# A change to a kernel

A Trainium2 kernel in raw Bass. Each change is traced through the code before it is run; then its result is given, and at the end why.

## The inputs

From the reference program:

~~~python
kernel_name = 'mk_gnn_preln_d4_gnn_r16_82a6d6'
~~~

The reference program's inputs, by name, type and shape:

~~~text
x: float32 [6250, 256]
src: int32 [106250]
dst: int32 [106250]
edge_attr_10: float32 [106250, 10]
edge_attr_4: float32 [106250, 4]
edge_weight: float32 [106250]
node_vec1: float32 [6250, 1]
L0_gnn_W_li0: float32 [64, 64]
L0_gnn_W_li1: float32 [64, 64]
L0_gnn_W_lm0: float32 [64, 64]
L0_gnn_W_lm1: float32 [64, 64]
L0_gnn_W_mlp1: float32 [10, 100]
L0_gnn_W_mlp2: float32 [100, 256]
L0_gnn_W_lo0: float32 [128, 64]
L0_gnn_W_lo1: float32 [128, 64]
L1_gnn_W: float32 [4, 256, 64]
L1_gnn_att: float32 [4, 128]
L2_gnn_w_nbr: float32 [256, 256]
L2_gnn_w_own: float32 [256, 256]
L2_gnn_bias: float32 [256]
L3_gnn_Wq: float32 [256, 256]
L3_gnn_bq: float32 [256]
L3_gnn_Wk: float32 [256, 256]
L3_gnn_bk: float32 [256]
L3_gnn_Wv: float32 [256, 256]
L3_gnn_bv: float32 [256]
L3_gnn_Wo: float32 [256, 256]
L3_gnn_bo: float32 [256]
L3_gnn_W1: float32 [256, 512]
L3_gnn_b1: float32 [512]
L3_gnn_W2: float32 [512, 256]
L3_gnn_b2: float32 [256]
L3_gnn_bn1_g: float32 [256]
L3_gnn_bn1_b: float32 [256]
L3_gnn_bn2_g: float32 [256]
L3_gnn_bn2_b: float32 [256]
~~~

## The kernel

This version passes the check below. Parts that the changes do not touch are left out, as marked.

~~~python
import math
import numpy as np
N = 6250
D = 256
E = 106250
P = 128
NT = 2 * math.ceil(N / P / 2)
NP = NT * P
FULL, REST = N // P, N % P
ET = math.ceil(E / P)
EPAD = ET * P
U, U2 = 8, 16
# ... lines 13 to 19 left out
MUL = 64
NBAS, NHID = 10, 100
# ... lines 22 to 24 left out
def build(nc, a, out):
# ... lines 26 to 32 left out
    ds = bass.ds
    def dram(name, shape, dt=F32):
        return nc.dram_tensor(name, shape, dt).ap()
    stages = []
    class Stage(ExitStack):
# ... lines 38 to 42 left out
        def sb(self, name, shape, dt=F32):
            return self.enter_context(nc.sbuf_tensor(name + self.tag, list(shape), dt))
# ... lines 45 to 51 left out
        def sem(self, name):
            handle = nc.alloc_semaphore(name + self.tag)
            self.sems.append(handle)
            return handle
        def __exit__(self, *exc):
            if self.sems and exc[0] is None:
# ... lines 58 to 60 left out
    def chain(eng, sem, base=0):
# ... lines 62 to 66 left out
        return link
    dst_pad, src_pad, w_pad = dram("dst_pad", [EPAD], I32), dram("src_pad", [EPAD], I32), dram("w_pad", [EPAD])
    a4_pad, a10_pad = dram("a4_pad", [EPAD * 4]), dram("a10_pad", [EPAD * NBAS])
# ... lines 70 to 76 stand in the diff
    rel_rows = dram("step_rel", [KP, P], BF16)
    turned3 = dram("turned3", [2, P, NP])
    base0, x1, x3 = dram("base0", [NP, D]), dram("x1", [NP, D]), dram("x3", [NP, D])
    top = Stage()
    with top:
# ... lines 82 to 92 left out
        rstd, shift = top.sb("rstd", [P, NT]), top.sb("shift", [P, NT])
# ... lines 94 to 135 left out
        def adder(dve, acc, pM, R, s_m, s_acc, node):
            def do(k, j):
# ... lines 138 to 140 left out
                nc.vector.tensor_tensor(at, at, pM[j % R][:, :], ALU.add).then_inc(s_acc, 1)
            return do
        def edge_attention(H, tab, whole, W, node_sc, slope, zero_to, loops):
# ... lines 144 to 148 left out
            with Stage() as se:
                G = se.sb("G", [P, 2 * C, W])
                pS = se.enter_context(nc.psum_tensor("pS" + se.tag, [P, SLOTS * 512], F32))
# ... lines 152 to 175 left out
                s_R, s_f, s_bt, s_al, s_msg, s_m, s_out, s_rs, s_v, s_z, s_rows = (
                    se.sem(n) for n in ("s_R", "s_f", "s_bt", "s_al", "s_msg", "s_m", "s_out", "s_rs", "s_v", "s_z", "s_rows"))
# ... lines 178 to 198 left out
                with nc.Block() as block:
# ... lines 200 to 235 left out
                    def _(dve):
# ... lines 237 to 330 left out
                        def rescale(b_):
# ... lines 332 to 335 left out
                            row = pS[:, ds(at[0], 1), 0:W]
# ... lines 337 to 386 left out
                    def _(act):
                        def copied(b_, j):
# ... lines 389 to 391 left out
                            nc.scalar.activation(tile(whole, to[j]), sum_of(of[j]), ACT.Copy).then_inc(s_out, 1)
# ... lines 393 to 395 left out
                        to, of = {}, {}
# ... lines 397 to 502 left out
        def edge_sum(u, rows, acc, hT, srcT, w_own, bias):
            with Stage() as se:
                G = se.sb("G", [P, RING, D])
                stepT = se.sb("stepT", [1, 2, KP], I32)
                R = 4
                one = [se.sb(f"one{j}", [P, P]) for j in range(R)]
                pM = [se.ps(f"pM{j}", [P, D]) for j in range(R)]
                pO = [se.ps(f"pO{j}", [P, D]) for j in range(2)]
                w_sb, b_sb = se.sb("w_sb", [P, 2, D]), se.sb("b_sb", [1, D])
                s_w, s_o = se.sem("s_w"), se.sem("s_o")
# ... lines 513 to 521 left out
                with nc.Block() as block:
# ... lines 523 to 529 left out
                    def _(dve):
# ... lines 531 to 535 left out
                        def add(k, j):
# ... lines 537 to 539 left out
                            nc.vector.tensor_tensor(at, at, pM[j % R][:, :], ALU.add).then_inc(s_acc, 1)
                            n = own_at(k)
                            if n is not None:
                                dve.wait_ge(s_o, n + 1)
                                dve.wait_ge(s_acc, added(k))
                                nc.vector.tensor_tensor(acc[:, n, :], acc[:, n, :], pO[n % 2][:, :], ALU.add).then_inc(s_acc, 1)
                        steps(dve, u, (AHEAD, load), (0, mark), (LAG, add))
                    @block.sync
                    def _(sp):
                        sp.dma_start(w_sb[:, :, :], w_own.rearrange("(c p) n -> p c n", p=P)).then_inc(s_w, 16)
                        sp.dma_start(b_sb[:, :], bias.rearrange("(a n) -> a n", a=1)).then_inc(s_w, 16)
# ... lines 551 to 555 left out
                    def _(pe):
                        pe.wait_ge(s_w, 32)
# ... lines 558 to 565 left out
                        def scatter(k, j):
# ... lines 567 to 573 left out
                            nc.tensor.matmul(pM[j % R][:, :], one[j % R][:, :], tile(G, slot[j]), start=True, stop=True).then_inc(s_m, 1)
                            n = own_at(k)
                            if n is not None:
                                freed(pe, s_acc, added(EVERY * (n - 1) - 1) + 1 if n >= 2 else 0)
                                nc.tensor.matmul(pO[n % 2][:, :], ones[0:1, :], b_sb[0:1, :], start=True, stop=False)
                                for c in range(2):
                                    ins = nc.tensor.matmul(pO[n % 2][:, :], hT[:, n, c * P:(c + 1) * P], w_sb[:, c, :], start=False, stop=(c == 1))
# ... lines 581 to 585 left out
            link(nc.vector.tensor_scalar(t, t, -0.5, 1.5, ALU.mult, ALU.add))
            link(nc.vector.tensor_tensor(r, r, t, ALU.mult))
        def tile(t, n):
# ... lines 589 to 595 stand in the diff
                yT = [st.sb(f"yT{j}", [P, D]) for j in range(NY)]
# ... lines 597 to 603 stand in the diff
                row = [st.sb(f"row{j}", [P, RW]) for j in range(2)]
                aux = [st.sb(f"aux{j}", [P, D]) for j in range(2)]
                s_w, s_y, s_t, s_yt, s_o, s_ae, s_de = (st.sem(n) for n in ("s_w", "s_y", "s_t", "s_yt", "s_o", "s_ae", "s_de"))
# ... lines 607 to 610 left out
                if beside is not None:
                    beside.begin(st)
                loads = []
                n_st = len(store)
                AH = 8 if beside is None else 12
                def turned_rows(n, j):
                    return yT[n % NY][:, :] if keep is None else tile(keep, n)
                with nc.Block() as block:
                    @block.sync
                    def _(sp):
# ... lines 621 to 623 left out
                        for dst, src in load(w_sb, b_sb):
                            loads.append(sp.dma_start(dst, src).then_inc(s_w, 16))
                        def out_rows(n, j):
                            for m in (0, 1) if n == 0 else (n + 1,):
                                if spill is not None and m < NT:
                                    sp.wait_ge(s_yt, m + 1)
                                    sp.dma_start(spill[:, :, m * P:(m + 1) * P].rearrange("c p e -> p c e"),
                                                 yT[m % NY][:, :].rearrange("p (c e) -> p c e", c=2)).then_inc(s_spill[m % NY], 16)
# ... lines 632 to 634 left out
                            for dst, src in store:
                                sp.dma_start(dst(n), src(row[j], aux[j])).then_inc(s_st[j], 16)
# ... lines 637 to 655 left out
                    def _(pool):
                        link = chain(pool, s_ln)
                        link(pool.memset(expo[:, :], -0.5))
                        def scales(g):
# ... lines 660 to 674 left out
                            pool.tensor_tensor(shift[:, at], mean[:, at], rstd[:, at], ALU.mult).then_inc(s_sh, 1)
                        for n in range(NT + GT):
                            if finish is not None and n < NT:
                                finish.second(pool, n)
                            if n >= GT and n % GT == 0:
                                scales(n // GT - 1)
                                if beside is not None:
                                    beside.rest(pool, n // GT - 2)
                    @block.scalar
                    def _(act):
                        if saved is not None:
                            act.dma_start(*saved).then_inc(s_sv, 16)
                        def norm(n, j):
                            if beside is not None:
                                beside.copies(act, n)
# ... lines 690 to 697 stand in the diff
                        def end(n, j):
                            act.wait_ge(s_o, n + 1)
                            freed(act, s_st[j], 8 * n_st * (n - j))
                            act_end(act, n, j, pO[j], row[j], aux[j]).then_inc(s_ae, 1)
                        for n in range(-AH - 6, NT + 2):
                            if finish is not None:
                                finish.scalar(act, n + AH + 6)
                            if 0 <= n < NT:
                                norm(n, n % 2)
                            if turn_on_act and 0 <= n - 1 < NT:
# ... lines 708 to 711 left out
                    def _(dve):
                        def statistics(n):
                            if finish is not None:
                                finish.ready(dve, n)
                            nc.vector.bn_stats(bn[:, n, :], tile(x_sb, n)).then_inc(s_bn, 1)
                        def turned(n, j):
# ... lines 718 to 722 left out
                            nc.vector.tensor_copy(turned_rows(n, j), pT[j][:, :]).then_inc(s_yt, 1)
                        def end(n, j):
                            dve.wait_ge(s_o, n + 1)
                            freed(dve, s_st[j], 8 * n_st * (n - j))
                            dve_end(dve, n, j, pO[j], row[j], aux[j], s_ae, b_sb).then_inc(s_de, 1)
                        if finish is not None:
                            finish.prepare(dve)
                        for n in range(-AH - 4, NT + 2):
                            if finish is not None:
                                finish.vector(dve, n + AH)
                            if 0 <= n + AH < NT:
                                statistics(n + AH)
                            if 0 <= n < NT:
                                if beside is not None:
                                    beside.lowest(dve, n)
                                if not turn_on_act:
                                    turned(n, n % 2)
                            if 0 <= n - 2 and dve_end is not None:
# ... lines 741 to 747 stand in the diff
                            for c in range(2):
                                ins = nc.tensor.transpose(pT[j][:, c * P:(c + 1) * P], y[j][:, c * P:(c + 1) * P], ident[:, :])
                            ins.then_inc(s_t, 1)
                        def multiply(n, j):
                            pe.wait_ge(s_yt, n + 1)
# ... lines 753 to 759 stand in the diff
                            ins.then_inc(s_o, 1)
                        if finish is not None:
                            finish.weights(pe)
                        for n in range(-AH - 5, NT + 1):
                            if finish is not None:
                                finish.tensor(pe, n + AH)
                            if 0 <= n < NT:
                                turn(n, n % 2)
                            if 0 <= n - 1:
                                multiply(n - 1, (n - 1) % 2)
        with Stage() as st0:
            a4S = st0.sb("a4S", [P, 4, KP])
            attr = st0.sb("attr", [P, NT])
            sc_f = st0.sb("sc_f", [P, NT])
            sc_m = st0.sb("sc_m", [P, NT])
# ... lines 775 to 789 stand in the diff
                    frow, trow = rowA[0:1, 0:ET], rowB[0:1, 0:ET]
                    kcol, tk, nk, nkc, base = (sx.sb(n, [P, KB]) for n in ("kcol", "tk", "nk", "nkc", "base"))
                    tki, nki = sx.sb("tki", [P, KB], I32), sx.sb("nki", [P, KB], I32)
                    slot, etile = sx.sb("slot", [P, 3, KB], I32), sx.sb("etile", [P, 2, KB], I32)
                    relK, dstK = sx.sb("relK", [P, KB, P]), sx.sb("dstK", [P, KB, P])
                    recK = sx.sb("recK", [P, KB, 5, P])
                    relH = sx.sb("relH", [P, KB, P], BF16)
                    many = dstK[0:1, :, :].rearrange("a b k -> a (b k)")
                    gdst, gsrc, gw = sx.sb("gdst", [P, KB, P], I32), sx.sb("gsrc", [P, KB, P], I32), sx.sb("gw", [P, KB, P])
                    g4 = [sx.sb(f"g4_{j}", [P, 4 * P]) for j in range(2)]
                    hiO = [sx.sb(f"hiO{z}", [P, HC, HI], BF16) for z in range(2)]
                    loO = [sx.sb(f"loO{z}", [P, HC, LO], BF16) for z in range(2)]
                    digits = sx.sb("digits", [P, LO, KP // LO])
                    lanes = sx.sb("lanes", [NG, 2, LO, HI, LO])
                    nodeG, nhG = sx.sb("nodeG", [NG, 2, LO]), sx.sb("nhG", [NG, 2, LO, NT])
                    col = sx.sb("col", [P, 3, KB])
                    deg, degt = sx.sb("deg", [P, NT]), sx.sb("degt", [P, NT])
                    pB = [sx.ps(f"pB{j}", [P, 512]) for j in range(2)]
                    pT = [sx.ps(f"pT{j}", [P, 512]) for j in range(4)]
                    pC, pZ = sx.ps("pC", [P, NT]), sx.ps("pZ", [P, 512])
# ... lines 810 to 816 stand in the diff
                    s_pc, s_deg, s_sq, s_col, s_cr, s_rr, s_join, s_jc, s_out, s_rec = (
                        sx.sem(n) for n in ("s_pc", "s_deg", "s_sq", "s_col", "s_cr", "s_rr", "s_join", "s_jc", "s_out", "s_rec"))
                    s_x, s_a = sx.sem("s_x"), sx.sem("s_a")
                    def rows_of(t):
                        return t.rearrange("(t q) -> t q", t=ET)
                    with nc.Block() as block:
                        @block.sync
                        def _(sp):
# ... lines 825 to 827 left out
                            for dst, src, w in ((dst_pad, a["dst"], 1), (src_pad, a["src"], 1), (w_pad, a["edge_weight"], 1),
                                                (a4_pad, a["edge_attr_4"].rearrange("e c -> (e c)"), 4),
                                                (a10_pad, a["edge_attr_10"].rearrange("e c -> (e c)"), NBAS)):
                                sp.dma_start(dst[0:E * w].rearrange("(a b) -> a b", a=50 * w),
                                             src.rearrange("(a b) -> a b", a=50 * w)).then_inc(s_pad, 16)
                            sp.wait_ge(s_zero, 3)
                            sp.dma_start(dst_pad[E:EPAD].rearrange("(a b) -> a b", a=1), padi[0:1, 0, 0:EPAD - E]).then_inc(s_pad, 16)
                            sp.dma_start(src_pad[E:EPAD].rearrange("(a b) -> a b", a=1), padi[0:1, 1, 0:EPAD - E]).then_inc(s_pad, 16)
# ... lines 836 to 847 stand in the diff
                                sp.dma_start(attr[:, 0:FULL], vec[0:FULL * P].rearrange("(t p) -> p t", p=P)).then_inc(s_a, 16)
                                sp.dma_start(attr[0:REST, FULL:FULL + 1], vec[FULL * P:N].rearrange("(p o) -> p o", o=1)).then_inc(s_a, 16)
                            sp.wait_ge(s_nd, 3)
                            with nc.allow_non_contiguous_dma(reason="896 step entries"):
                                sp.dma_start(node_i.rearrange("(b p) -> p b", p=P), nki[:, :]).then_inc(s_ndd, 16)
                                sp.dma_start(node_f.rearrange("(b p) -> p b", p=P), nkc[:, :]).then_inc(s_ndd, 16)
                                for q in range(3):
# ... lines 855 to 865 stand in the diff
                            with nc.allow_non_contiguous_dma(reason="896 step entries"):
                                sp.dma_start(nodeG[:, :, :], node_f.rearrange("(h g s) -> g h s", h=2, s=LO)).then_inc(s_ndr, 16)
                            sp.wait_ge(s_gw, 16 * KB)
                            sp.dma_start(x_sb[:, 0:FULL, :], a["x"][0:FULL * P, :].rearrange("(t p) c -> p t c", p=P)).then_inc(s_x, 16)
                            sp.wait_ge(s_zero, 6)
                            sp.dma_start(x_sb[0:REST, FULL, :], a["x"][FULL * P:N, :]).then_inc(s_x, 16)
                            sp.wait_ge(s_rel, KB + 1)
                            sp.dma_start(rel_rows.rearrange("(b p) e -> p b e", p=P), relH[:, :, :]).then_inc(s_rec, 16)
                            sp.wait_ge(s_out, 1)
                            sp.dma_start(rec.rearrange("(b p) w e -> p b w e", p=P), recK[:, :, :, :]).then_inc(s_rec, 16)
# ... lines 876 to 882 stand in the diff
                        def _(pool):
                            pool.iota(kcol[:, :], [[P, KB]], base=0, channel_multiplier=1,
                                      allow_small_or_imprecise_dtypes=True).then_inc(s_const, 1)
# ... lines 886 to 894 left out
                            pool.wait_ge(s_tk, 1)
# ... lines 896 to 908 left out
                                                        bass.IndirectOffsetOnAxis(ap=tki[:, b:b + 1], axis=0)).then_inc(s_g10[b % 2], 16)
                        @block.vector
                        def _(dve):
# ... lines 912 to 918 stand in the diff
                            nc.vector.memset(nodeR[0:1, 0:LAG], 0)
                            link = chain(dve, s_v)
# ... lines 921 to 932 left out
                            nc.vector.tensor_copy(tki[:, :], tk[:, :]).then_inc(s_tk, 1)
# ... lines 934 to 940 left out
                            nc.vector.tensor_scalar(etile[:, 0, :], tk[:, :], 1.0, None, ALU.add).then_inc(s_nd, 1)
                            nc.vector.tensor_scalar(etile[:, 1, :], etile[:, 1, :], RING - 1, None, ALU.bitwise_and).then_inc(s_nd, 1)
                            nc.vector.tensor_copy(nki[:, :], nkc[:, :]).then_inc(s_nd, 1)
# ... lines 944 to 974 left out
                            dve.wait_ge(s_ndr, 48)
# ... lines 976 to 1023 left out
                        def _(pe):
                            pe.wait_ge(s_zero, 7)
# ... lines 1026 to 1089 left out
                        def _(act):
# ... lines 1091 to 1122 left out
                                nc.scalar.activation(lanes[:, h, :, :, :].rearrange("g s i l -> g l s i"),
                                                     pT[h][0:NG, :].rearrange("g (l s i) -> g l s i", l=LO, s=LO), ACT.Copy).then_inc(s_ln, 1)
                            act.wait_ge(s_deg, 2)
# ... lines 1126 to 1131 stand in the diff
                                                   ALU.mult, ALU.add)
                    return nc.vector.scalar_tensor_tensor(
                        aux[:, MUL:D].rearrange("p (k m) -> p m k", m=3), pO[1][:, MUL:D].rearrange("p (m k) -> p m k", m=3),
                        sc_m[:, ds(n, 1)], xt[:, MUL:D].rearrange("p (k m) -> p m k", m=3), ALU.mult, ALU.add)
                class Parts:
                    def begin(self, st):
                        self.part = [st.sb(f"part{j}", [P, 3, NBAS, P], BF16) for j in range(KB)]
                        self.s_hi, self.s_rest, self.s_mid, self.s_low, self.s_r10 = (
                            st.sem(n) for n in ("s_hi", "s_rest", "s_mid", "s_low", "s_r10"))
                    def copies(self, act, n):
                        for b in range(5) if n == 0 else [n // 2 + 4] if n in (2, 4) else []:
                            nc.scalar.activation(self.part[b][:, 0, :, :], c10[b], ACT.Copy).then_inc(self.s_hi, 1)
                        b = (n - 8) // GT
                        if n % GT == 8 % GT and 0 <= b < KB:
                            act.wait_ge(self.s_rest, b + 1)
                            nc.scalar.activation(self.part[b][:, 1, :, :], c10[b], ACT.Copy).then_inc(self.s_mid, 1)
                    def rest(self, pool, b):
                        if 0 <= b < KB:
                            pool.wait_ge(self.s_hi, b + 1)
                            pool.tensor_tensor(c10[b], c10[b], self.part[b][:, 0, :, :], ALU.subtract).then_inc(self.s_rest, 1)
                    def lowest(self, dve, n):
                        b = (n - 10) // GT
                        if n % GT == 0 and 0 <= b < KB:
                            dve.wait_ge(self.s_mid, b + 1)
                            nc.vector.tensor_tensor(self.part[b][:, 2, :, :], c10[b], self.part[b][:, 1, :, :], ALU.subtract).then_inc(self.s_low, 1)
                    def stores(self, sp, n):
                        b = (n - 13) // GT
                        if n % GT == 3 and 0 <= b < KB:
                            sp.wait_ge(self.s_low, b + 1)
# ... lines 1161 to 1171 stand in the diff
                    NQ, GS, NZ = K // 4, 8, 3
                    G = se.sb("G", [P, GS, D])
                    KW = 96
                    w1, wr = se.sb("w1", [KW, NHID]), se.sb("wr", [KW, NHID])
# ... lines 1176 to 1185 left out
                    pM = [se.ps(f"pM{j}", [P, 2 * D]) for j in range(2)]
                    pI = se.ps("pI", [P, P])
                    s_w, s_z, s_c, s_i, s_y, s_v, s_p = (se.sem(n) for n in ("s_w", "s_z", "s_c", "s_i", "s_y", "s_v", "s_p"))
# ... lines 1189 to 1192 left out
                    s_zero, s_w9 = se.sem("s_zero"), se.sem("s_w9")
# ... lines 1194 to 1202 left out
                    with nc.Block() as block:
                        @block.sync
                        def _(sp):
                            sp.wait_ge(s_w9, 1)
                            for r in range(3):
                                for i in range(3):
                                    at = 32 * r + NBAS * i
                                    sp.dma_start(w1[at:at + NBAS, :], a["L0_gnn_W_mlp1"]).then_inc(s_w, 16)
                            for q, c in enumerate((0, 1, 3, 2)):
                                sp.dma_start(w2s[:, q * MUL:(q + 1) * MUL], a["L0_gnn_W_mlp2"][:, c * MUL:(c + 1) * MUL]).then_inc(s_w, 16)
                            for q in range(NQ):
# ... lines 1214 to 1216 left out
                                for r in range(3):
                                    sp.dma_start(a10T[q % 2][32 * r:32 * r + 3 * NBAS, :, :], rec10[4 * q:4 * q + 4, :, :].rearrange("s c e -> c s e")).then_inc(s_a[q % 2], 16)
                                if q == 0:
                                    sp.wait_ge(s_zero, 1)
# ... lines 1221 to 1224 left out
                        def _(pool):
                            def two(q):
                                pool.wait_ge(s_y, 4 * q + 4)
# ... lines 1228 to 1237 left out
                        def _(act):
                            def silu(q):
                                if 0 <= q < NQ:
                                    act.wait_ge(s_h, q + 1)
                                    freed(act, s_e, 4 * q - 4)
                                    nc.scalar.activation(hid[q % 2][:, :, :], pH[:, :, :], ACT.Silu, scale=1 / math.sqrt(NBAS)).then_inc(s_hs, 1)
                            def vectors(q, s):
                                if 0 <= q < NQ:
# ... lines 1246 to 1254 left out
                                    for m in range(3):
                                        to = slice(zi + 5 + m, ti + m + 1, ti - zi - 5)
                                        ins = nc.scalar.activation(zt[:, to, :], g[:, 0:m + 2:m + 1, :], ACT.Copy, scale=a4S[:, 1 + m, k:k + 1])
                                    ins.then_inc(s_y, 1)
# ... lines 1259 to 1266 left out
                        def _(dve):
                            nc.vector.memset(w1[:, :], 0.0).then_inc(s_w9, 1)
                            for j in range(2):
                                nc.vector.memset(a10T[j][:, :, :], 0.0).then_inc(s_w9, 1)
                            nc.vector.memset(zero[:, :], 0.0).then_inc(s_zero, 1)
                            nc.vector.memset(acc[:, 0:2 * CLEAR, :], 0.0).then_inc(s_z, 1)
                            nc.vector.tensor_copy(pI[:, :], iota[:, :]).then_inc(s_i, 1)
                            dve.wait_ge(s_w, 16 * 13)
# ... lines 1275 to 1292 left out
                            def dots(q):
                                if 0 <= q < NQ:
                                    dve.wait_ge(s_two, q + 1)
                                    z, t = z_of(q), t_of(q)
                                    nc.vector.tensor_tensor(z[:, :, 4, :], z[:, :, 4, :], t[:, :, 2, :], ALU.add).then_inc(s_v, 1)
                            def three(q, b, w):
                                if 0 <= q < NQ:
                                    dve.wait_ge(s_e, 4 * q + 4)
                                    dve.wait_ge(s_y, 4 * q + 4)
                                    z = z_of(q)[:, :, b:b + 3, :]
                                    nc.vector.tensor_tensor(z, pE[q % 2][:, :, w, :].unsqueeze(2).broadcast_to([P, 4, 3, MUL]), z, ALU.mult)
                            def pair(q):
                                if 0 <= q < NQ:
                                    dve.wait_ge(s_v, q + 1)
                                    z = z_of(q)[:, :, 0:5:4, :]
                                    nc.vector.tensor_tensor(z, pE[q % 2][:, :, 0:2, :], z, ALU.mult).then_inc(s_p, 1)
                            def add(q, s):
                                k = 4 * q + s
                                if 0 <= q < NQ:
# ... lines 1312 to 1320 left out
                                    to = tile(acc, at[k % 16])
                                    nc.vector.tensor_tensor(to, to, pM[k % 2][:, :], ALU.add).then_inc(s_acc, 1)
# ... lines 1323 to 1334 left out
                        def _(pe):
                            pe.wait_ge(s_w, 16 * 13)
# ... lines 1337 to 1348 left out
                            def scatter(q, s):
                                if 0 <= q < NQ:
# ... lines 1351 to 1355 left out
                                    nc.tensor.matmul(pM[k % 2][:, :], one[q % 2][:, s, :], z_of(q)[:, s, :, :], start=True, stop=True).then_inc(s_m, 1)
# ... lines 1357 to 1363 left out
                x_sb = acc[:, :, 0:D]
                class Layer0End:
                    R = 20
                    def begin(self, st):
                        self.wo = st.sb("wo", [P, 2, MUL])
                        self.w, self.wp, self.att = st.sb("w1", [P, 2, D + 2 * H1]), st.sb("wp", [P, 2, D]), st.sb("att", [P, H1, 2 * F1])
# ... lines 1370 to 1374 left out
                        self.s_wo, self.s_w1, self.s_ms, self.s_t, self.s_mt, self.s_o, self.s_x, self.s_c, self.s_x1 = (
                            st.sem(n) for n in ("s_wo", "s_w1", "s_ms", "s_t0", "s_mt", "s_o0", "s_x", "s_c", "s_x1"))
                    def load(self, sp, n):
                        if n == 0:
                            sp.dma_start(self.wo[:, 0, :], a["L0_gnn_W_lo0"]).then_inc(self.s_wo, 16)
                            sp.dma_start(self.wo[0:MUL, 1, :], a["L0_gnn_W_lo1"][MUL:2 * MUL, :]).then_inc(self.s_wo, 16)
                            sp.dma_start(self.wo[MUL:P, 1, :], a["L0_gnn_W_lo1"][0:MUL, :]).then_inc(self.s_wo, 16)
                        if n == 4:
                            for h in range(H1):
                                sp.dma_start(self.w[:, :, h * F1:(h + 1) * F1], a["L1_gnn_W"][h].rearrange("(c p) f -> p c f", p=P)).then_inc(self.s_w1, 16)
                            sp.dma_start(self.att[:, :, :].rearrange("p h f -> p (h f)"),
                                         a["L1_gnn_att"].rearrange("(a h) f -> a (h f)", a=1).broadcast_to([P, H1 * 2 * F1])).then_inc(self.s_w1, 16)
                        freed(sp, self.s_x, n - self.R + 1)
                        sp.dma_start(self.bs[n % self.R][:, :], base0[n * P:(n + 1) * P, :]).then_inc(self.s_b[n % self.R], 16)
# ... lines 1389 to 1395 left out
                    def scalar(self, act, n):
                        if 0 <= n < NT:
                            freed(act, self.s_t, n - 1)
                            nc.scalar.activation(self.ms[n % 2][:, :, :].rearrange("p (c h) k -> p h c k", h=2),
                                                 tile(acc, n).rearrange("p (h c k) -> p h c k", h=2, k=MUL), ACT.Copy,
                                                 scale=sc_o[:, ds(n, 1)]).then_inc(self.s_ms, 1)
# ... lines 1402 to 1413 left out
                    def vector(self, dve, m):
# ... lines 1415 to 1422 left out
                        if 0 <= n < NT:
                            dve.wait_ge(self.s_o, n + 1)
                            dve.wait_ge(self.s_b[n % self.R], n // self.R * 16 + 16)
                            bs, pO, to = self.bs[n % self.R], self.pO[n % 2], tile(x_sb, n)
# ... lines 1427 to 1455 left out
                def act_end(act, n, j, pO, row, aux):
# ... lines 1457 to 1461 left out
        with Stage() as s12:
            whole = s12.sb("acc1", [P, NT + 1, D + H1])
            acc = whole[:, 1:NT + 1, :]
            x_sb = acc[:, :, 0:D]
# ... lines 1466 to 1527 left out
            def act_end(act, n, j, pO, row, aux):
                return nc.scalar.activation(row[:, :], pO[0][:, :], ACT.Copy)
            with Stage() as st2:
                hT, srcT = st2.sb("hT2", [P, NT, D]), st2.sb("srcT", [P, ET], I32)
                node_stage(2, x_sb, rstd, shift, [D],
                           lambda w, b: [(w[0][:, :, :], a["L2_gnn_w_nbr"].rearrange("(c p) n -> p c n", p=P))],
                           [0], act_end, None, [(lambda n: table[2][ds(n * P, P), :], lambda row, aux: row[:, :])], keep=hT, finish=Layer1End(),
                           turn_on_act=True)
                edge_sum(U2, table[2], x_sb, hT, srcT, a["L2_gnn_w_own"], a["L2_gnn_bias"])
            F3 = D // H3
            with Stage() as st:
                qk = [st.sb(f"qk{j}", [P, 2 * D]) for j in range(2)]
                s_l = st.sem("s_l")
                def act_end(act, n, j, pO, row, aux):
                    act.wait_ge(s_l, 3 * n + 3)
                    return nc.scalar.activation(tile(score3, n), row[:, D:D + H3], ACT.Copy)
                def dve_end(dve, n, j, pO, row, aux, s_ae, b):
# ... lines 1545 to 1554 left out
                node_stage(3, x_sb, rstd, shift, [2 * D, D], qkv, [2 * D, D], act_end, dve_end,
                           [(lambda n: table[3][ds(n * P, P), :], lambda row, aux: row[:, :])], RW=D + H3,
                           saved=(x3.rearrange("(t p) c -> p t c", p=P), x_sb), spill=turned3)
        with Stage() as st3:
# ... lines 1559 to 1563 left out
            WIDE = GN * P
            LAST = N - (NG - 1) * WIDE
            FB = 2 * D // P
            accT = st3.sb("accT", [P, 2, NU * P])
            w1, w2, b1 = st3.sb("w1", [P, 2, 2 * D]), st3.sb("w2", [P, FB, D]), st3.sb("b1", [P, FB])
# ... lines 1569 to 1571 left out
            scale, offset = st3.sb("scale", [P, 2]), st3.sb("offset", [P, 2])
# ... lines 1573 to 1610 left out
            with Stage() as st:
# ... lines 1612 to 1615 left out
                vT, yT = [st.sb(f"vT{j}", [P, 2, WIDE]) for j in range(2)], [st.sb(f"yT{j}", [P, 2, WIDE]) for j in range(2)]
                norm = BatchNorm(st)
                pT = [st.ps(f"pT{j}", [P, 2, P]) for j in range(2)]
                pO = [[st.ps(f"pO{j}_{c}", [P, WIDE]) for c in range(2)] for j in range(2)]
                s_w, s_b, s_c, s_at, s_t, s_tc, s_o, s_e, s_l, s_ff = (
                    st.sem(n) for n in ("s_w", "s_b", "s_c", "s_at", "s_t", "s_tc", "s_o", "s_e", "s_l", "s_ff"))
                s_v = [st.sem(f"s_v{j}") for j in range(4)]
                s_y = [st.sem(f"s_y{j}") for j in range(2)]
# ... lines 1624 to 1626 left out
                with nc.Block() as block:
# ... lines 1628 to 1649 left out
                    def _(dve):
# ... lines 1651 to 1657 left out
                        wide = lambda t, n: t[:, n, :].unsqueeze(2).broadcast_to([P, H3, F3])
# ... lines 1659 to 1704 left out
                    def _(pe):
# ... lines 1706 to 1711 left out
                        def multiply(g):
                            if g == 0:
                                pe.wait_ge(s_w, 16)
                            pe.wait_ge(s_tc, min(GN * g + GN, NU))
                            pe.wait_ge(s_y[g % 2], g // 2 * 16 + 16)
                            freed(pe, s_e, 2 * (g - 1))
                            for c in range(2):
                                to = pO[g % 2][c][:, 0:size(g)]
                                nc.tensor.matmul(to, ident[:, :], yT[g % 2][:, c, 0:size(g)], start=True, stop=False)
                                for k in range(2):
                                    ins = nc.tensor.matmul(to, wo[:, k, c * P:(c + 1) * P], vT[g % 2][:, k, 0:size(g)], start=False, stop=(k == 1))
                                ins.then_inc(s_o, 1)
# ... lines 1724 to 1731 left out
            x_sb = acc[:, :, 0:D]
            with Stage() as st:
                h1 = [st.sb(f"h1_{j}", [P, 2, WIDE]) for j in range(3)]
                fT = [st.sb(f"fT{j}", [P, FB, WIDE]) for j in range(2)]
                norm = BatchNorm(st)
                pF = [st.ps(f"pF{q}", [P, WIDE]) for q in range(FB)]
                pO = [[st.ps(f"pO{j}_{c}", [P, WIDE]) for c in range(2)] for j in range(2)]
# ... lines 1739 to 1800 left out
            with Stage() as st:
# ... lines 1802 to 1804 left out
                with nc.Block() as block:
                    @block.scalar
                    def _(act):
                        for g in range(NG):
                            for c in range(2):
                                freed(act, s_t, GN * (g - 2))
                                nc.scalar.activation(zT[g % 3][:, c, 0:size(g)], accT[:, c, group(g)], ACT.Identity,
                                                     bias=offset[:, c:c + 1], scale=scale[:, c:c + 1]).then_inc(s_z, 1)
# ... lines 1813 to 1850 left out
~~~

## The check

Each version is built for the chip and then run in the instruction-level simulator with its race detector on. The run must end, and the outputs must be finite and agree with the reference within bounds. A version can fail by a data race, a semaphore race, a deadlock, NaN or inf, wrong values, a read of memory that it has not written, or a refusal by the build. The simulator fills memory that was never written with NaN and refuses most reads of bytes that still belong to an earlier tile. The race detector takes semaphore waits and drains, with what follows from them, as order. Queue order serves between TensorE's matmuls and transposes, except in the row-tile case below; on another engine it does not order a compute instruction's write after an earlier compute instruction's read, whatever the distance. It also counts as data races, when nothing orders them, two engines on one PSUM bank and 32-partition quadrant, reads included; two matmuls from different row tiles of one tiling mode into one bank and quadrant; and two Pool instructions in which different Q7 cores both read or both write the same 16 partitions, the cores being counted from each operand's start partition. A wait on an engine's compute instruction covers its earlier compute instructions. Most reads of SBUF or PSUM bytes last written under another tensor's name are refused, padding included.

## Change 1, to the kernel above

~~~diff
--- before.py
+++ after.py
@@ -70,7 +70,6 @@
     node_i, node_f = dram("step_node_i", [KP], I32), dram("step_node_f", [KP])
     node_s = dram("step_slots", [3, KP], I32)
     node_t = dram("step_tiles", [2, KP], I32)
-    wbig = dram("wbig", [D, 2 * D])
     table = [dram(f"table{n}", [NP, w]) for n, w in enumerate((D, D + H1, D, D + H3))]
     rec, rows = dram("step_rec", [KP, 5, P]), dram("step_rows", [4, KP + 1])
     rec10 = dram("step_a10", [KP, 3 * NBAS, P], BF16)
@@ -589,7 +588,7 @@
             return t[:, ds(n, 1), :].rearrange("p a c -> p (a c)")
         GT = 5
         def node_stage(layer, x_sb, rstd, shift, wide, load, biases, act_end, dve_end, store, RW=D, keep=None,
-                       finish=None, saved=None, beside=None, turn_on_act=False, spill=None):
+                       finish=None, saved=None, beside=None, turn_on_act=False, spill=None, blocks=None):
             with Stage() as st:
                 y = [st.sb(f"y{j}", [P, D]) for j in range(2)]
                 NY = 2 if spill is None else 4
@@ -597,7 +596,7 @@
                 s_spill = [st.sem(f"s_spill{j}") for j in range(NY)]
                 if finish is not None:
                     finish.begin(st)
-                w_sb = [st.sb(f"w_sb{q}", [P, 2, w]) for q, w in enumerate(wide)] if finish is None or finish.w is None else [finish.w]
+                w_sb = [st.sb(f"w_sb{q}", [P, 2, w]) for q, w in enumerate(wide if blocks is None else ())] if finish is None or finish.w is None else [finish.w]
                 b_sb = [st.sb(f"b_sb{q}", [P, w]) if w else None for q, w in enumerate(biases)]
                 pT = [st.ps(f"pT{j}", [P, D]) for j in range(2)]
                 pO = [[st.ps(f"pO{j}_{q}", [P, w]) for q, w in enumerate(wide)] for j in range(2)]
@@ -690,8 +689,11 @@
                             if n % GT == 0:
                                 act.wait_ge(s_sh, n // GT + 1)
                             freed(act, s_t, n - 1)
-                            nc.scalar.activation(y[j][:, :], tile(x_sb, n), ACT.Relu, bias=shift[:, ds(n, 1)],
-                                                 scale=rstd[:, ds(n, 1)]).then_inc(s_y, 1)
+                            if blocks is not None:
+                                ins = blocks.norm(y[j], tile(x_sb, n), n)
+                            else:
+                                ins = nc.scalar.activation(y[j][:, :], tile(x_sb, n), ACT.Relu, bias=shift[:, ds(n, 1)], scale=rstd[:, ds(n, 1)])
+                            ins.then_inc(s_y, 1)
                         def turned(n, j):
                             act.wait_ge(s_t, n + 1)
                             nc.scalar.activation(turned_rows(n, j), pT[j][:, :], ACT.Copy).then_inc(s_yt, 1)
@@ -741,7 +743,8 @@
                                 end(n - 2, n % 2)
                     @block.tensor
                     def _(pe):
-                        pe.wait_ge(s_w, 16 * len(loads))
+                        if loads:
+                            pe.wait_ge(s_w, 16 * len(loads))
                         def turn(n, j):
                             pe.wait_ge(s_y, n + 1)
                             freed(pe, s_yt, n - 1)
@@ -753,7 +756,9 @@
                             freed(pe, s_ae, n - 1)
                             if dve_end is not None:
                                 freed(pe, s_de, n - 1)
-                            for q, w in enumerate(wide):
+                            if blocks is not None:
+                                ins = blocks.multiply(pO[j], turned_rows(n, j))
+                            for q, w in enumerate(wide if blocks is None else ()):
                                 for c in range(2):
                                     ins = nc.tensor.matmul(pO[j][q][:, :], turned_rows(n, j)[:, c * P:(c + 1) * P], w_sb[q][:, c, :],
                                                            start=(c == 0), stop=(c == 1))
@@ -775,15 +780,15 @@
             sc_o = st0.sb("sc_o", [P, NT])
             with Stage() as st:
                 x_sb = st.sb("x_in", [P, NT, D])
+                w0 = st.sb("w0", [P, 2, 2, P])
                 g10 = [st.sb(f"g10_{j}", [P, NBAS * P]) for j in range(2)]
                 turned_of = lambda t: t[:, :].rearrange("k (e c) -> k c e", c=NBAS)
                 c10 = [st.sb(f"c10_{j}", [P, NBAS, P])[:, :, :] for j in range(KB - 2)] + [turned_of(g10[b % 2]) for b in (KB - 2, KB - 1)]
                 with Stage() as sx:
                     FT, HC, HI, LO = E // P, P // 2, 32, 4
                     NG = KP // LO // 2
-                    zf = sx.sb("zf", [P, 2 * D])
+                    zf = sx.sb("zf", [NBAS, P])
                     padi = sx.sb("padi", [1, 2, P], I32)
-                    gt = sx.sb("gt", [MUL, 2, 3, 3 * MUL])
                     first = sx.sb("first", [1, ET], I32)
                     rowA, rowB, hit = (sx.sb(n, [P if n == "hit" else 1, KP + 1]) for n in ("rowA", "rowB", "hit"))
                     join = sx.sb("join", [1, KP + 1])
@@ -810,7 +815,7 @@
                     HALF = (ET - 1) // 2
                     outK, gsf, hiF, loF, below = recK[:, :, 1, :], recK[:, :, 3, :], recK[:, :, 0, :], recK[:, :, 4, :], recK[:, :, 2, :]
                     s_const, s_zero, s_pad, s_first, s_row, s_ts = (sx.sem(n) for n in ("s_const", "s_zero", "s_pad", "s_first", "s_row", "s_ts"))
-                    s_v, s_tk, s_nd, s_ndd, s_ndr, s_w1, s_w2 = (sx.sem(n) for n in ("s_v", "s_tk", "s_nd", "s_ndd", "s_ndr", "s_w1", "s_w2"))
+                    s_v, s_tk, s_nd, s_ndd, s_ndr, s_w1 = (sx.sem(n) for n in ("s_v", "s_tk", "s_nd", "s_ndd", "s_ndr", "s_w1"))
                     s_gd, s_gs, s_gw, s_p10, s_tr, s_cp = (sx.sem(n) for n in ("s_gd", "s_gs", "s_gw", "s_p10", "s_tr", "s_cp"))
                     s_g4, s_g10 = ([sx.sem(f"{n}{j}") for j in range(2)] for n in ("s_g4", "s_g10"))
                     s_rel, s_src, s_oh, s_ch, s_ev, s_dt, s_ln, s_nh = (sx.sem(n) for n in ("s_rel", "s_src", "s_oh", "s_ch", "s_ev", "s_dt", "s_ln", "s_nh"))
@@ -836,12 +841,11 @@
                             sp.dma_start(w_pad[E:EPAD].rearrange("(a b) -> a b", a=1), zf[0:1, 0:EPAD - E]).then_inc(s_pad, 16)
                             sp.dma_start(a4_pad[4 * E:4 * EPAD].rearrange("(a b) -> a b", a=4), zf[0:4, 0:EPAD - E]).then_inc(s_pad, 16)
                             sp.dma_start(a10_pad[NBAS * E:NBAS * EPAD].rearrange("(a b) -> a b", a=NBAS), zf[0:NBAS, 0:EPAD - E]).then_inc(s_pad, 16)
-                            for r in range(2):
-                                sp.dma_start(wbig[r * P:(r + 1) * P, :], zf[:, :]).then_inc(s_w1, 16)
                             sp.wait_ge(s_zero, 4)
-                            for f, w1 in enumerate(("L0_gnn_W_li1", "L0_gnn_W_lm1")):
-                                for m in range(3):
-                                    sp.dma_start(gt[:, f, m, m * MUL:(m + 1) * MUL], a[w1]).then_inc(s_w1, 16)
+                            for f, (first_of, other) in enumerate((("L0_gnn_W_li0", "L0_gnn_W_li1"), ("L0_gnn_W_lm0", "L0_gnn_W_lm1"))):
+                                for c, half, name in ((0, 0, first_of), (0, 1, other), (1, 0, other), (1, 1, other)):
+                                    at = slice(half * MUL, half * MUL + MUL)
+                                    sp.dma_start(w0[at, c, f, at], a[name]).then_inc(s_w1, 16)
                             sp.wait_ge(s_zero, 5)
                             vec = a["node_vec1"].rearrange("n o -> (n o)")
                             with nc.allow_non_contiguous_dma(reason="6250 attributes, node on partition"):
@@ -855,11 +859,6 @@
                                     sp.dma_start(node_s[q, :].rearrange("(b p) -> p b", p=P), slot[:, q, :]).then_inc(s_ndd, 16)
                                 for q in range(2):
                                     sp.dma_start(node_t[q, :].rearrange("(b p) -> p b", p=P), etile[:, q, :]).then_inc(s_ndd, 16)
-                            sp.wait_ge(s_w1, 128)
-                            for f, w0 in enumerate(("L0_gnn_W_li0", "L0_gnn_W_lm0")):
-                                sp.dma_start(wbig[0:MUL, f * D:f * D + MUL], a[w0]).then_inc(s_w2, 16)
-                                sp.dma_start(wbig[MUL:D, f * D + MUL:(f + 1) * D].rearrange("(u m) c -> u m c", m=3),
-                                             gt[:, f, :, :]).then_inc(s_w2, 16)
                             sp.wait_ge(s_ndd, 112)
                             sp.dma_start(nodeR[0:1, LAG:KP + LAG], node_i.rearrange("(a k) -> a k", a=1)).then_inc(s_ndr, 16)
                             sp.dma_start(nodeA[0:1, :], node_i.rearrange("(a k) -> a k", a=1)).then_inc(s_ndr, 16)
@@ -876,7 +875,7 @@
                             for r, row in enumerate((join, rowA, rowB, hit)):
                                 sp.dma_start(rows[r:r + 1, :], row[0:1, :]).then_inc(s_rec, 16)
                             sp.wait_ge(s_rec, 96)
-                            sp.wait_ge(s_w2, 64)
+                            sp.wait_ge(s_w1, 128)
                             sp.wait_ge(s_x, 32)
                             sp.wait_ge(s_ndr, 48)
                         @block.gpsimd
@@ -912,7 +911,7 @@
                             nc.vector.memset(zf[:, :], 0.0).then_inc(s_zero, 1)
                             nc.vector.memset(padi[0:1, 0, :], NOWHERE).then_inc(s_zero, 1)
                             nc.vector.memset(padi[0:1, 1, :], 0).then_inc(s_zero, 1)
-                            nc.vector.memset(gt[:, :, :, :], 0.0).then_inc(s_zero, 1)
+                            nc.vector.memset(w0[:, :, :, :], 0.0).then_inc(s_zero, 1)
                             nc.vector.memset(attr[:, :], 0.0).then_inc(s_zero, 1)
                             nc.vector.memset(x_sb[:, FULL:NT, :], 0.0).then_inc(s_zero, 1)
                             nc.vector.memset(ones[:, :], 1.0).then_inc(s_zero, 1)
@@ -1126,6 +1125,17 @@
                             nc.scalar.activation(dis[:, :], deg[:, :], ACT.Sqrt).then_inc(s_sq, 1)
                 def act_end(act, n, j, pO, row, aux):
                     return nc.scalar.activation(row[:, :], pO[0][:, 0:D], ACT.Copy, scale=sc_f[:, ds(n, 1)])
+                class Blocks:
+                    def norm(self, y, xt, n):
+                        scaled = dict(bias=shift[:, ds(n, 1)], scale=rstd[:, ds(n, 1)])
+                        nc.scalar.activation(y[:, 0:MUL], xt[:, 0:MUL], ACT.Relu, **scaled)
+                        return nc.scalar.activation(y[:, MUL:D].rearrange("p (m k) -> p k m", m=3),
+                                                    xt[:, MUL:D].rearrange("p (k m) -> p k m", m=3), ACT.Relu, **scaled)
+                    def multiply(self, pO, yT):
+                        for c in range(2):
+                            for f in range(2):
+                                ins = nc.tensor.matmul(pO[f][:, c * P:(c + 1) * P], yT[:, c * P:(c + 1) * P], w0[:, c, f, :], start=True, stop=True)
+                        return ins
                 def dve_end(dve, n, j, pO, row, aux, s_ae, b):
                     xt = tile(x_sb, n)
                     nc.vector.scalar_tensor_tensor(aux[:, 0:MUL], pO[1][:, 0:MUL], sc_m[:, ds(n, 1)], xt[:, 0:MUL],
@@ -1161,11 +1171,10 @@
                             sp.dma_start(rec10[b * P:(b + 1) * P, :, :], self.part[b][:, :, :, :].rearrange("k i c e -> k (i c) e")).then_inc(self.s_r10, 16)
                     def stored(self, sp):
                         sp.wait_ge(self.s_r10, 16 * KB)
-                node_stage(0, x_sb, rstd, shift, [D, D],
-                           lambda w, b: [(w[q][:, :, :], wbig[:, q * D:(q + 1) * D].rearrange("(c p) n -> p c n", p=P)) for q in range(2)],
+                node_stage(0, x_sb, rstd, shift, [D, D], lambda w, b: [],
                            [0, 0], act_end, dve_end,
                            [(lambda n: table[0][ds(n * P, P), :], lambda row, aux: row[:, :]),
-                            (lambda n: base0[ds(n * P, P), :], lambda row, aux: aux[:, :])], beside=Parts())
+                            (lambda n: base0[ds(n * P, P), :], lambda row, aux: aux[:, :])], beside=Parts(), blocks=Blocks())
             with Stage() as st:
                 acc = st.sb("acc0", [P, NT, 2 * D])
                 with Stage() as se:
~~~

### Trace

1. Hunks, in order.
- a. DRAM `wbig` removed.
- b. `node_stage` gains `blocks=None`.
- c. `w_sb` becomes an empty list when `blocks` is given.
- d. `norm` on ScalarE calls `blocks.norm`; `s_y` is incremented on the returned instruction.
- e. PE waits on `s_w` only `if loads`.
- f. `multiply` calls `blocks.multiply`; the `wide` loop is skipped; `s_o` follows `ins`.
- g. New SBUF `w0` [128,2,2,128] in stage `st`; `zf` shrinks to [10,128]; `gt` removed.
- h. `s_w2` removed.
- i. Zero fill of `wbig` and the six `gt` loads replaced by eight loads into `w0` on `s_w1`.
- j. `wait_ge(s_w1, 128)` and four `wbig` DMAs removed from the middle of the SP queue.
- k. End of the SP block waits `s_w1 >= 128` in place of `s_w2 >= 64`.
- l. Fourth memset now clears `w0`.
- m. Class `Blocks`: two activations into `y`, four matmuls into `pO[0]`, `pO[1]`.
- n. Layer 0 call: empty load list, `blocks=Blocks()`.

2. Old arithmetic. Rows 0:64 of `wbig` hold W0 in columns f·256+0:64. Row 64+3u+m takes `gt[u, f, m, :]`, which is W1[u, :] in columns m·64:(m+1)·64 of 192 and zero elsewhere. So out[64+64m+v] = Σ_u y[64+3u+m]·W1[u,v]. The output is m-major, matching `"p (m k) -> p m k"` in `dve_end`.

3. New arithmetic. The second activation writes `y` viewed `"p (m k) -> p k m"` from `xt` viewed `"p (k m) -> p k m"`, both [128,64,3]. Element (k,m): y[64+64m+k] = relu(x[64+3k+m]·scale+bias). Check: k=0,m=1 gives y[128] from x[65]; k=63,m=2 gives y[255] from x[255]. After the transpose, chunk c=0 has partitions 0:64 scalars and 64:128 m=0; chunk c=1 has m=1 and m=2. The loads put (c0,half0)=W0, (c0,half1)=W1, (c1,half0)=W1, (c1,half1)=W1 at `w0[at, c, f, at]`, the diagonal blocks. `pO[f][:, c*P:(c+1)*P] = yT_c.T @ w0[:, c, f, :]` gives columns 0:64 through W0, 64:128 for m=0, 128:192 for m=1, 192:256 for m=2. f=0 is li, f=1 is lm, as `wbig[:, q*D:...]` had it. The layout equals that of step 2. Weight shapes are [64,64] by the old destinations `wbig[0:MUL, ..MUL]` and `gt[:, f, m, MUL wide]`.

4. Does anything else read the permuted `yT` or `y`? The layer 0 call passes no `keep` and no `spill`; `dve_end` reads `tile(x_sb, n)`, unpermuted. Only `multiply` consumes it.

5. Writers of `w0`. The memset is the fourth `s_zero` increment (zf 1, padi 2 and 3, w0 4), and `sp.wait_ge(s_zero, 4)` precedes the eight loads. The eight destinations are disjoint (c, f, partition half), the off-diagonal blocks keep the memset's zero. Every byte is written under the name `w0`. It is allocated in `st`, outside `sx`, so it lives through `node_stage(0, ...)`.

6. `s_w1` count: 2×4 loads × 16 = 128, the same total as the old 2+6. The single wait is for the full 128, so no partial count is used. The removed mid-queue wait guarded only the removed `wbig` DMAs; the `nodeR`, `nodeA`, `nodeG` loads that follow keep `wait_ge(s_ndd, 112)`.

7. Is PE's first read of `w0` ordered after those loads, now that `pe.wait_ge(s_w, ...)` is skipped? SP waits for 128 before its block ends. The block and stage exit lines are left out. A printed chain starts from SP only through that exit, the same one `s_x >= 32` uses for `x_sb`, loaded in `sx` and read by DVE's `bn_stats` with no wait when `finish is None`. `wait_ge(s_w1, 128)` stands before `wait_ge(s_x, 32)` on SP, so whatever carries the `x_sb` order to DVE carries `w0` too. From DVE: `bn_stats` → `s_bn` → Pool `scales` (lines left out) → `s_sh` → ACT `norm` → `s_y` → PE `turn`, then `multiply`. The transitive order holds.

8. Other users of `s_w` in the stage: biases are [0,0], so `b_sb` is [None, None]. Lines 621 to 623 are left out. With zero loads `s_w` is allocated and never incremented, and the one printed wait is skipped.

9. The two activations on ScalarE. They write disjoint columns, y[0:64] and y[64:256], and both only read `x_sb`, `shift`, `rstd`. `s_y` rides on the second, and the check states that a wait on an engine's compute instruction covers its earlier compute instructions. Both follow `act.wait_ge(s_sh, ...)` and `freed(act, s_t, n - 1)`: n=0,1 no wait; n=2 needs `s_t >= 1`, the transposes of tile 0 out of y[0]; n=49 needs 48, tile 47 out of y[1]. The count stays one per tile, 50 in all. The neighbours `beside.copies` touch `part` and `c10`, `end` touches `pO` and `row`; neither overlaps `y`. Operands: SBUF fp32, dim 0 the partition, free steps (1, 64) out and (3, 1) in, inside the row. The pointer operands are those of the old call.

10. PSUM flags. Order per tile: (c0,f0), (c0,f1), (c1,f0), (c1,f1), each `start=True, stop=True`. The Trainium skill, "PSUM — Partial Sum Buffer", states that a first matmul clears the written-bits of the bank, not the data, and that packing independent first matmuls into a bank is fine when nothing accumulates. The c=1 matmul clears bits over columns 0:128, whose data stay readable, and no matmul adds afterwards. Together they write all 256 columns. If `pO[j][0]` and `pO[j][1]` shared a bank the result would be the same. All use K=128, M=128 from partition 0, so there is one row tile. N=128 fits a bank.

11. PSUM order. `multiply` keeps `wait_ge(s_yt, n+1)`, `freed(pe, s_ae, n-1)` and `freed(pe, s_de, n-1)` before the new matmuls. For n=2 both must be ≥1, so tile 0's readers of pO[0] are done. `ins` is the last matmul, and the Trainium skill, "TensorE: Matmul & The Clock Gate", states that matmuls finish in program order, so `s_o` covers all four. ACT reads `pO[j][0]` and DVE `pO[j][1]`, allocations and waits unchanged. `yT[n % 2]` reuse waits sit in lines left out and count `s_o` or similar, whose totals are unchanged.

12. `zf` at [10,128]. EPAD−E = 831·128−106250 = 118 ≤ 128; the printed reads are `zf[0:1]`, `zf[0:4]`, `zf[0:10]` × 118 columns, all in bounds. The only printed full-width read was the removed `wbig` fill.

13. Space per partition. Inside `sx`: +2048 B (`w0`), −1536 B (`zf` 2048→512), −4608 B (`gt`): smaller. In `node_stage`: +2048 B, −4096 B (two `w_sb`): smaller. Reusing `first_of`, `other`, `name`, `at`, `c` as locals in the SP function shadows nothing printed; the old loop variable `w0` is gone, so `w0` resolves to the tile in the SP function, the VectorE memset and `Blocks.multiply`.

14. Weighing. No fault was found: values match by steps 2 and 3, counts match, operands are legal. The riskiest new access is PE's read of `w0[:, c, f, :]` without its own wait, closed by `sp.wait_ge(s_w1, 128)` at the end of the earlier block and the chain of step 7. The version is expected to pass.

Verdict before the run: it passes the check (chance of passing: 88 in 100).

### Result

The version passed the check.

## Why change 1 passed

A near version failed with a data race:

~~~text
PsumBankConflict: PSUM bank conflict (core 0): DVE READ(pO0_0_5) and the earlier Activation READ(pO0_0_5) both use PSUM bank 2, partitions 0-31, and nothing orders them: the earlier instruction is Activation instruction #98 and engine DVE is only synchronized with Activation instructions through #97.
Prior Instruction I-1583 : ACT Activation wait:S[s_o_5]>=1 out=[dt.float32@row0_5_set:[[256, 128], [1, 256]]] in=[dt.float32@pO0_0_5_set:[[512, 128], [1, 256]], 0, dt.float32@sc_f_2_set:[[50, 128], [1, 1]], 0] func=ActivationFunctionType.Copy  update:S[s_ae_5]++1
[cut]
~~~

From that version to this one:

~~~diff
--- before.py
+++ after.py
@@ -758,5 +758,5 @@
                                 freed(pe, s_de, n - 1)
                             if blocks is not None:
-                                ins = blocks.multiply(pO[j][0], turned_rows(n, j))
+                                ins = blocks.multiply(pO[j], turned_rows(n, j))
                             for q, w in enumerate(wide if blocks is None else ()):
                                 for c in range(2):
@@ -1133,15 +1133,14 @@
                                                     xt[:, MUL:D].rearrange("p (k m) -> p k m", m=3), ACT.Relu, **scaled)
                     def multiply(self, pO, yT):
-                        to = pO.rearrange("p (f b k) -> p f b k", f=2, b=4)
                         for c in range(2):
-                            ins = nc.tensor.matmul(to[:, :, 2 * c:2 * c + 2, :], yT[:, c * P:(c + 1) * P], w0[:, c, :, :], start=True, stop=True)
+                            for f in range(2):
+                                ins = nc.tensor.matmul(pO[f][:, c * P:(c + 1) * P], yT[:, c * P:(c + 1) * P], w0[:, c, f, :], start=True, stop=True)
                         return ins
                 def dve_end(dve, n, j, pO, row, aux, s_ae, b):
                     xt = tile(x_sb, n)
-                    pM = pO[0][:, D:2 * D]
-                    nc.vector.scalar_tensor_tensor(aux[:, 0:MUL], pM[:, 0:MUL], sc_m[:, ds(n, 1)], xt[:, 0:MUL],
+                    nc.vector.scalar_tensor_tensor(aux[:, 0:MUL], pO[1][:, 0:MUL], sc_m[:, ds(n, 1)], xt[:, 0:MUL],
                                                    ALU.mult, ALU.add)
                     return nc.vector.scalar_tensor_tensor(
-                        aux[:, MUL:D].rearrange("p (k m) -> p m k", m=3), pM[:, MUL:D].rearrange("p (m k) -> p m k", m=3),
+                        aux[:, MUL:D].rearrange("p (k m) -> p m k", m=3), pO[1][:, MUL:D].rearrange("p (m k) -> p m k", m=3),
                         sc_m[:, ds(n, 1)], xt[:, MUL:D].rearrange("p (k m) -> p m k", m=3), ALU.mult, ALU.add)
                 class Parts:
@@ -1173,6 +1172,6 @@
                     def stored(self, sp):
                         sp.wait_ge(self.s_r10, 16 * KB)
-                node_stage(0, x_sb, rstd, shift, [2 * D], lambda w, b: [],
-                           [0], act_end, dve_end,
+                node_stage(0, x_sb, rstd, shift, [D, D], lambda w, b: [],
+                           [0, 0], act_end, dve_end,
                            [(lambda n: table[0][ds(n * P, P), :], lambda row, aux: row[:, :]),
                             (lambda n: base0[ds(n * P, P), :], lambda row, aux: aux[:, :])], beside=Parts(), blocks=Blocks())
~~~

The easiest place to break was the PSUM output of `Blocks.multiply`. ScalarE's `act_end` and VectorE's `dve_end` both start on `s_o >= n + 1`, and layer 0's `dve_end` has no wait on `s_ae`, so their reads can overlap. The check, and the Trainium skill, "PSUM — Partial Sum Buffer", count two engines on one bank and quadrant as a collision, reads at disjoint columns included.

The change keeps `[D, D]` in the `node_stage(0, ...)` call. `pO[f][:, c * P:(c + 1) * P]` therefore fills two tiles: ScalarE reads `pO[0][:, 0:D]` and VectorE reads `pO[1]`, as in the passing kernel. Each tile is 256 fp32, half a bank. Their placement lies in `st.ps`, which is left out; the run reported no conflict.

The near version passed `[2 * D]`: one tile of 512 fp32, exactly one 2 KiB bank, with `pM = pO[0][:, D:2 * D]`. Its message names an Activation read (I-1583, waiting only on `s_o_5`) and a DVE read of `pO0_0_5` in bank 2, partitions 0-31, with nothing ordering them. The DVE side is likely the first `scalar_tensor_tensor` of `dve_end`. Message and skill page agree. The chip was not run.

The trace in hindsight. The trace named `w0` as the riskiest access, not the shared bank. Step 11 decided it, in passing: "ACT reads `pO[j][0]` and DVE `pO[j][1]`, allocations and waits unchanged".

Step 10 is false in one sentence: "If `pO[j][0]` and `pO[j][1]` shared a bank the result would be the same." That holds for the written-bits alone; a shared bank puts unordered ScalarE and VectorE reads together, as the near version's message shows.

The counts hold: 128 on `s_w1`, 118 padding columns, 2048, 1536, 4608 and 4096 bytes.

Steps 7 and 8, the `yT` reuse in step 11 and the bank placement rested on left-out lines; the pass settles them in the simulator.

To carry over. When a change rewrites which PSUM tiles a matmul group fills, list every engine that reads each bank afterwards. Two engines released by the same semaphore must read different banks or quadrants, or be ordered by semaphore waits and drains, with what follows from them, even at disjoint columns.
